# A change to a kernel

A Trainium2 kernel in raw Bass. Each change is traced through the code before it is run; then its result is given, and at the end why.

## The inputs

From the reference program:

~~~python
kernel_name = 'mk_decoder_preln_d1_seqx_r4_0e5453'
~~~

The reference program's inputs, by name, type and shape:

~~~text
x: float32 [8, 512, 256]
ctx_1024: float32 [8, 512, 256]
L0_attn_W_A: float32 [16, 256]
L0_attn_W_V: float32 [256, 256]
L0_attn_W_O: float32 [256, 256]
L0_attn_b_O: float32 [256]
L0_xattn_WK: float32 [256, 256]
L0_xattn_WV: float32 [256, 256]
L0_xattn_WQ: float32 [256, 256]
L0_ffn_router_w: float32 [256, 16]
L0_ffn_wg_r: float32 [16, 256, 64]
L0_ffn_wu_r: float32 [16, 256, 64]
L0_ffn_wd_r: float32 [16, 64, 256]
L0_ffn_wg_s: float32 [2, 256, 128]
L0_ffn_wu_s: float32 [2, 256, 128]
L0_ffn_wd_s: float32 [2, 128, 256]
~~~

## The kernel

This version passes the check below. Parts that the changes do not touch are left out, as marked.

~~~python
from contextlib import ExitStack
import concourse.bass as bass
from concourse import mybir
P = 128
ALU = mybir.AluOpType
ACT = mybir.ActivationFunctionType
AX = mybir.AxisListType
F32 = mybir.dt.float32
F16 = mybir.dt.float16
BF16 = mybir.dt.bfloat16
U32 = mybir.dt.uint32
I32 = mybir.dt.int32
B, S, E = 8, 512, 256
H, D = 16, 16
NE, MR = 16, 64
C = S // P
K2 = E // P
NSH = 2
PAIRS = NE * MR // P
MID = NSH + PAIRS
PAD = P
ZROW = PAD + S
# ... lines 23 to 30 left out
X_MIX = 64.0
X_QK = 1024.0
X_Q = 256.0
# ... lines 34 to 41 stand in the diff
CONTEXT_AT = {5: (4, (0, 1)), 6: (4, (2, 3)), 7: (5, (0, 1)), 8: (5, (2,))}
CONTEXT_BEFORE = {3: (3, (2,)), 4: (3, (3,))}
SAME_PAIR = {5: 2, 6: 4, 7: 6}
# ... lines 45 to 48 left out
    def __init__(self, sem, per_round, before=0):
        self.sem, self.per_round, self.before = sem, per_round, before
    def at(self, n, count):
        return n * self.per_round + (count + self.before)
class Banks:
    def __init__(self, order, banks, ready, taken):
        assert len(order) % 2 == 0
        self.order, self.banks = order, banks
        self.reached = {}
        n = len(order)
        self.ready, self.taken = Signal(ready, n, n), Signal(taken, n, n)
    def bank(self, use):
        return self.banks[self.order.index(use) % 2]
    def is_ready(self, it, use):
        return self.ready.at(it, self.order.index(use) + 1)
    def was_ready(self, it, use):
        return self.ready.at(it, self.order.index(use) + 1 - len(self.order))
    def is_taken(self, it, use):
        return self.taken.at(it, self.order.index(use) + 1)
    def is_free(self, it, use):
        return self.taken.at(it, self.order.index(use) - 1)
    def reach(self, eng, signal, it, use=None):
        key = (id(eng), signal is self.ready)
        at = self.reached.get(key, 0)
# ... lines 73 to 85 left out
def three_passes(pe, out, stationary, moving, start, stop, **kw):
    pe.matmul(out, stationary[0], moving[0], start=start, stop=False, **kw)
    pe.matmul(out, stationary[0], moving[1], start=False, stop=False, **kw)
    return pe.matmul(out, stationary[1], moving[0], start=False, stop=stop, **kw)
def decoder_layer(nc, x, xr, ctxT, wa, wv, wo, bo, wq, wk, wvx, rw, gu_s, wd_s, gu_r, wd_r, out):
    with ExitStack() as ctx:
        def sb(name, shape, dt=F32):
            return ctx.enter_context(nc.sbuf_tensor(name, shape, dt))
        def bank(name, shape=(P, 512), dt=F32):
            return ctx.enter_context(nc.psum_tensor(name, list(shape), dt))
        def sem(name):
            return ctx.enter_context(nc.semaphore(name))
        def sig(name, per_batch, before=0):
            return Signal(sem(name), per_batch, before)
# ... lines 100 to 106 left out
        w_r = sb("w_r", [P, 2, K2, NE], F16)
# ... lines 108 to 130 left out
        val = sb("val", [P, 2, C, E], F16)
        cT_in = sb("cT_in", [P, K2, S])
        cT = sb("cT", [P, 2, K2, S], F16)
        mix = sb("mix", [P, K2, 2, C, P], F16)
        mixT_by_k = sb("mixT", [P, K2, 2, S], F16)
        mixT = mixT_by_k[:].rearrange("p k a s -> p a k s")
        vx = sb("vx", [P, 2, C, E], F16)
        qT = sb("qT", [P, 2, K2, S], F16)
        x_res = sb("x_res", [P, C, E])
        h2 = sb("h2", [P, C, E])
        h2T = sb("h2T", [P, 2, K2, S], F16)
# ... lines 142 to 144 left out
        s_scaled = sb("s_scaled", [P, C])
        s_rsum = sb("s_rsum", [P, C])
        prob = sb("prob", [P, 2, S])
# ... lines 148 to 154 stand in the diff
        top_f = sb("top_f", [P, C, 2])
        l_shift = sb("l_shift", [P, C, NE])
        l_exp = sb("l_exp", [P, C, NE])
# ... lines 158 to 167 left out
        combT = sb("combT", [NE, S])
        gated = sb("gated", [P, SLOTS, S])
        mid = sb("mid", [P, 2, SLOTS, S], F16)
# ... lines 171 to 193 left out
        pieces += [(names.index("gu_r"), slice(k, k + 1), slice(at, at + NR // 2))
                   for k in range(K2) for at in range(0, NR, NR // 2)]
        pieces += [(names.index("wd_r"), slice(at, at + PAIRS // 2), slice(None)) for at in range(0, PAIRS, PAIRS // 2)]
        borrowed = {"gu_s": (x_out, 0), "wd_s": (h3, 0), "wo": (h3, 2), "wvx": (x_res, 0)}
        stage = sb("stage", [P, sum(k * n for name, _, _, k, n in loads if name not in borrowed)])
        staged, at = {}, 0
        for name, _, _, k, n in loads:
            if name in borrowed:
                buffer, c = borrowed[name]
                flat = buffer[:, c:c + k * n // E].rearrange("p c e -> p (c e)")
# ... lines 204 to 207 left out
        comb_rows = stage[:, 0:PAIRS * S].rearrange("p (q s) -> p q s", q=PAIRS)
        cT_ins = 4 * [cT_in[:], mid[:].rearrange("p a j s -> p (a j s)").bitcast(F32)[:, 0:K2 * S]
                  .rearrange("p (k s) -> p k s", k=K2)]
# ... lines 211 to 217 stand in the diff
                          q_v[1].rearrange("p (a c e) -> p a c e", a=2, c=C)))
        pairs += [pairs[2], pairs[4], pairs[4]]
        pairs[4] = (x_out[:].rearrange("p c e -> p (c e)").bitcast(F16).rearrange("p (a k s) -> p a k s", a=2, k=K2),
                    pairs[4][0].rearrange("p a k s -> p (a k s)").rearrange("p (a c e) -> p a c e", a=2, c=C))
        turned = Banks(TURNED, [bank(f"turned{k}") for k in range(2)], sem("turned_ready"), sem("turned_taken"))
        score = Banks(SCORE, [bank(f"score{k}") for k in range(2)], sem("score_ready"), sem("score_taken"))
        rows = Banks(ROWS, [bank(f"rows{k}") for k in range(2)], sem("rows_ready"), sem("rows_taken"))
        wide = bank("wide", [P, 2, 512])
        comb_dram = nc.dram_tensor("comb_scratch", [NE, S], F32, kind="Internal").ap()
        q_dram = nc.dram_tensor("q_scratch", [B, P, 2 * K2 * S], F16, kind="Internal").ap()
        v_dram = nc.dram_tensor("v_scratch", [B, P, 2 * C * E], F16, kind="Internal").ap()
        z_dram = nc.dram_tensor("z_scratch", [B, 2 * H, ZROW], F16, kind="Internal").ap()
# ... lines 230 to 243 left out
        ctx_stored = [sem(f"ctx_stored{n}") for n in range(B)]
# ... lines 245 to 253 left out
        h_ready = [sig(f"h_ready{n}", 1 if n == 1 else 2, 1) for n in range(3)]
# ... lines 255 to 264 left out
        h1T_hi = sig("h1T_hi", 2)
        h1p_hi = sig("h1p_hi", 1)
# ... lines 267 to 273 stand in the diff
        z_hi = sig("z_hi", 1)
        z_split = sig("z_split", 1)
# ... lines 276 to 303 left out
        def hold(eng, signal, value):
            eng.wait_ge(signal.sem, value)
            eng.sem_inc(held[eng.engine], 1)
        def backwards(row):
            return row.rearrange("p (c t) -> p c t", t=P)[:, :, ::-1]
        def parts(t, *index):
            return [t[(slice(None), a, *index)] for a in range(2)]
# ... lines 311 to 322 left out
        def gate_slot(j, late):
            if late and j >= NSH:
                return toep_flat[:, 0:PAIRS * 2 * S].bitcast(F32)[:, (j - NSH) * S:(j - NSH + 1) * S]
            return gated[:, j % SLOTS]
        def mid_slot(j, half, late):
            if late and j >= NSH:
# ... lines 329 to 334 stand in the diff
            return (pairs[n][1][:, half, 2 * (u - K2):2 * (u - K2) + 2].rearrange("p c e -> p (c e)"), X_VX / X_W)
        block = ctx.enter_context(nc.Block())
        @block.sync
        def _(sp):
            def load_x(b, turned_in=None):
                if turned_in is not None:
                    sp.wait_ge(turned.ready.sem, turned.is_ready(turned_in, "h1.1"))
                elif not isinstance(b, int) or b > 0:
                    sp.wait_ge(h1p_split.sem, h1p_split.at(b - 4, 1))
                rows_of = xr[b].rearrange("(c p) e -> p c e", p=P)
                first = isinstance(b, int) and b == 0
                if first:
                    sp.dma_start(x_in[:, 0:2], rows_of[:, 0:2]).then_inc(half_x[0], 16)
                some = slice(2, C) if first else slice(0, C)
                sp.dma_start(x_in[:, some], rows_of[:, some]).then_inc(x_loaded.sem, 16)
            def load_residual(b):
                if not isinstance(b, int) or b > 0:
                    sp.wait_ge(rows.taken.sem, rows.is_taken(b, "o2"))
                sp.dma_start(x_bo[:], x[b].rearrange("(c p) e -> p c e", p=P)).then_inc(xb_loaded.sem, 16)
            def move_mix(b):
                for g in range(K2):
                    hold(sp, mix_split, mix_split.at(b - 1, g + 1))
                    sp.dma_start(mixT_by_k[:, g].rearrange("p a (c s) -> p (a c) s", s=P),
                                 mix[:, g].rearrange("p a c e -> p (a c e)"), transpose=True).then_inc(mixT_moved[g].sem, 16)
            def move_h1(b):
                sp.wait_ge(rows.ready.sem, rows.is_ready(b - 1, "v2"))
# ... lines 361 to 366 stand in the diff
                sp.dma_start(cT_ins[n], ctxT[n].rearrange("(k p) s -> p k s", p=P)).then_inc(c_loaded[n], 16)
            def store_context(n):
                sp.wait_ge(ctx_taken.sem, ctx_taken.at(n, UNITS))
                for dram, buf, inner in ((q_dram, pairs[n][0], "p a k s -> p (a k s)"),
                                         (v_dram, pairs[n][1], "p a c e -> p (a c e)")):
                    sp.dma_start(dram[n], buf.rearrange(inner)).then_inc(ctx_stored[n], 16)
            def fetch_context(it, b):
                if isinstance(b, int):
                    sp.wait_ge(ctx_stored[b], 32)
                sp.wait_ge(turned.ready.sem, turned.is_ready(it, "p3"))
                sp.dma_start(qT[:].rearrange("p a k s -> p (a k s)"), q_dram[b]).then_inc(ctx_loaded.sem, 16)
                sp.dma_start(vx[:].rearrange("p a c e -> p (a c e)"), v_dram[b]).then_inc(ctx_loaded.sem, 16)
            def spread_comb(it, b):
                sp.wait_ge(turned.taken.sem, turned.is_taken(it, "combT"))
                sp.dma_start(comb_dram, combT[:]).then_inc(comb_stored.sem, 16)
# ... lines 382 to 415 left out
            def iteration(it, f, m, d, n, c=None):
# ... lines 417 to 466 left out
                        load_context(c + 1)
                if f and m:
# ... lines 469 to 474 stand in the diff
            iteration(0, True, False, False, True)
            iteration(1, True, True, False, True)
# ... lines 477 to 480 left out
        def _(pool):
# ... lines 482 to 495 left out
            pool.sem_inc(mid_split.sem, MID)
            def reciprocal_deviation(b, n, half=0):
                some = slice(2 * half, 2 * half + 2) if n == 2 else slice(0, C)
                hold(pool, aggr_done[n], aggr_done[n].at(b, half + 1))
                pool.tensor_scalar(var_eps[n][:, some], mean_var[n][:, some, 1], EPS, X_H ** -2, ALU.add,
                                   ALU.mult).then_inc(eps_added[n].sem, 1)
                pool.wait_ge(eps_added[n].sem, eps_added[n].at(b, half + 1))
                pool.tensor_tensor(rstd[n][:, some], var_eps[n][:, some], minus_half[:, some],
                                   ALU.pow).then_inc(rstd_done[n].sem, 1)
            def make_shift(b):
                pool.tensor_scalar(minus_mean[:, 2:C], mean_var[1][:, 2:C, 0], -1.0, None,
                                   ALU.mult).then_inc(mean_turned.sem, 1)
# ... lines 508 to 513 stand in the diff
                                   ALU.subtract).then_inc(mid_split.sem, 1)
            def finish(it, b):
                for j in range(MID):
# ... lines 517 to 523 left out
            def part_context_columns(n):
                for k in range(K2):
                    pool.wait_ge(c_hi.sem, c_hi.at(n, k + 1))
                    pool.tensor_tensor(cTs[n % 2][:, 1, k], cT_ins[n][:, k], cTs[n % 2][:, 0, k],
                                       ALU.subtract).then_inc(c_split.sem, 1)
            def iteration(it, f, m, d, n, c=None):
# ... lines 530 to 539 left out
                    part_context_columns(2)
                    part_context_columns(3)
                if m:
# ... lines 543 to 548 stand in the diff
                        part_context_columns(1)
                    if first and j in (0, 2):
                        part_context_columns(4 + j // 2)
                    if n and j == (4 if d else 5 if m else 1):
                        reciprocal_deviation(it + 1, 0)
                    if m and j == (7 if first else 5):
# ... lines 555 to 560 stand in the diff
                pool.wait_ge(aggr, 1)
                pool.sem_inc(held[pool.engine], 1)
                pool.tensor_scalar(var_eps[0][:, some], mean_var[0][:, some, 1], EPS, X_H ** -2, ALU.add,
                                   ALU.mult).then_inc(eps, 1)
                pool.wait_ge(eps, 1)
                pool.tensor_tensor(rstd[0][:, some], var_eps[0][:, some], minus_half[:, some],
# ... lines 567 to 569 left out
        def _(act):
            act.sem_inc(y_stored.sem, 16)
            def part_weights(some):
                for i in some:
# ... lines 574 to 576 left out
                    act.activation(dst[:, 0, k, at], staged[name][:, k, at], ACT.Copy, scale=X_W).then_inc(w_hi, 1)
            def part_product():
                for k in range(K2):
                    act.wait_ge(qk_product, k + 1)
                    act.activation(w_qk[:, 0, k], wide[:, k, 0:E], ACT.Copy,
                                   scale=X_QK / (X_W * X_W * 16)).then_inc(qk_hi, 1)
            def part_turned(it, b, dst, hi, use):
                for k in range(K2):
                    act.wait_ge(turned.ready.sem, turned.is_ready(it, f"{use}.{k}"))
                    act.activation(dst[:, 0, k], turned.bank(f"{use}.{k}")[:], ACT.Copy).then_inc(hi.sem, 1)
            def part_h1(b):
                act.wait_ge(h_ready[0].sem, h_ready[0].at(b, 2))
                if not isinstance(b, int) or b > 3:
# ... lines 590 to 595 stand in the diff
                for c in (2, 3):
                    last = act.activation(h2[:, c], x_res[:, c], ACT.Identity, bias=shift[:, c:c + 1],
                                          scale=rstd[1][:, c:c + 1])
                last.then_inc(h2_normed.sem, 1)
            def take_first_mix(g):
                act.wait_ge(mix_ready.sem, mix_ready.at(0, g + 1))
                act.activation(h2[:, :, P * g:P * g + P], wide[:, g].rearrange("p (c e) -> p c e", c=C), ACT.Copy,
                               scale=X_MIX / (X_Z * X_V)).then_inc(mix_taken, 1)
            def take_mix(b, g):
                act.wait_ge(mix_ready.sem, mix_ready.at(b, g + 1))
                act.activation(mix[:, g, 0].rearrange("p c e -> p (c e)"), wide[:, g], ACT.Copy,
                               scale=X_MIX / (X_Z * X_V)).then_inc(mix_hi.sem, 1)
            def part_values(it, b, c):
                act.wait_ge(rows.ready.sem, rows.is_ready(it, f"v{c}"))
                act.activation(val[:, 0, c:c + 2].rearrange("p c e -> p (c e)"), rows.bank(f"v{c}")[:], ACT.Copy,
                               scale=X_V / (X_H * X_W)).then_inc(val_hi.sem, 1)
            def part_context_columns(n):
# ... lines 613 to 615 left out
                for k in range(K2):
                    act.activation(cTs[n % 2][:, 0, k], cT_ins[n][:, k], ACT.Copy).then_inc(c_hi.sem, 1)
            def part_context(n, units):
                if n in SAME_PAIR and 0 in units:
                    act.wait_ge(ctx_stored[SAME_PAIR[n]], 32)
                for u in units:
                    act.wait_ge(ctx_ready.sem, ctx_ready.at(n, u + 1))
                    dst, scale = context_unit(n, u, 0)
                    act.activation(dst, wide[:, u % 2], ACT.Copy, scale=scale).then_inc(ctx_hi.sem, 1)
# ... lines 625 to 629 left out
            def part_prob(it, b, c):
                act.wait_ge(turned.ready.sem, turned.is_ready(it, f"pt{c}"))
# ... lines 632 to 634 left out
            def tanh(it, b, j, late=False):
                if not late or j < NSH:
                    act.wait_ge(mid_split.sem, mid_split.at(b, j + 1 - SLOTS))
                act.wait_ge(score.ready.sem, score.is_ready(it, f"g{j}"))
                act.activation(gate_slot(j, late), score.bank(f"g{j}")[:], ACT.Tanh,
                               scale=0.5 / (X_H * X_W)).then_inc(tanh_done.sem, 1)
            def part_mid(b, j, late=False):
                act.wait_ge(gated_done.sem, gated_done.at(b, j + 1))
                act.activation(mid_slot(j, 0, late), gate_slot(j, late), ACT.Copy).then_inc(mid_hi.sem, 1)
# ... lines 644 to 660 left out
            def part_z(b):
                if not isinstance(b, int) or b > 0:
                    act.wait_ge(z_stored.sem, z_stored.at(b, 0))
                act.wait_ge(score.taken.sem, score.is_taken(b, "z"))
                act.activation(z_parts[:, 0], z_exp[:], ACT.Copy, scale=z_rsum[:]).then_inc(z_hi.sem, 1)
            def keep_x(b):
                act.wait_ge(h_ready[2].sem, h_ready[2].at(b, 2))
                act.wait_ge(y_stored.sem, y_stored.at(b, 0))
                act.activation(x_out[:], x_res[:], ACT.Copy).then_inc(x_kept.sem, 1)
# ... lines 670 to 673 left out
            def iteration(it, f, m, d, n, c=None):
# ... lines 675 to 708 left out
                if c == 6:
                    act.wait_ge(ctx_stored[4], 32)
# ... lines 711 to 732 left out
                if m:
                    part_turned(it, it - 1, h2T, h2T_hi, "h2")
                if first:
                    part_context(3, (1,))
                if m:
# ... lines 738 to 743 stand in the diff
                        tanh(it, it - 2, j)
                    if d and j == MID - 1:
                        part_mid(it - 2, j - 1)
                    if first and j == AHEAD:
                        act.wait_ge(ctx_stored[1], 32)
                    if m and j < C + AHEAD:
                        part_prob(it, it - 1, j - AHEAD)
                        if first and j in CONTEXT_BEFORE:
# ... lines 752 to 757 stand in the diff
                        part_context_columns(4)
                    if first and j in CONTEXT_AT:
                        k, units = CONTEXT_AT[j]
# ... lines 761 to 770 stand in the diff
                    part_mid(it - 2, MID - 1)
                if n and d:
                    z_powers(it + 1)
                elif n:
                    part_turned(it, it + 1, h1T, h1T_hi, "h1")
            part_weights(range(2))
            part_turned(-1, 0, h1T, h1T_hi, "h1")
# ... lines 778 to 786 left out
        def _(dve):
            turned.begin(dve, turned.taken, "h1.0")
            for banks in (score, rows):
                dve.sem_inc(banks.taken.sem, len(banks.order))
            for n in range(3):
                dve.sem_inc(h_ready[n].sem, 1)
            dve.sem_inc(y_taken.sem, 4)
            def part_weights(some):
                for i in some:
# ... lines 796 to 798 left out
                    dve.scalar_tensor_tensor(dst[:, 1, k, at], staged[name][:, k, at], X_W, dst[:, 0, k, at],
                                             ALU.mult, ALU.subtract).then_inc(w_lo, 1)
            def part_product():
                for k in range(K2):
                    dve.wait_ge(qk_hi, k + 1)
                    dve.scalar_tensor_tensor(w_qk[:, 1, k], wide[:, k, 0:E], X_QK / (X_W * X_W * 16), w_qk[:, 0, k],
                                             ALU.mult, ALU.subtract).then_inc(qk_lo, 1)
# ... lines 806 to 809 left out
            def aggregate(b, n, last, half=0):
                last.then_inc(stats_done[n].sem, 1)
                hold(dve, stats_done[n], stats_done[n].at(b, half + 1))
                for c in range(2 * half, 2 * half + 2) if n == 2 else range(C):
# ... lines 814 to 821 stand in the diff
                                             ALU.subtract, ALU.mult)
                    if c % 2:
                        last.then_inc(h_ready[n].sem, 1)
            def part_turned(it, b, dst, hi, use):
                for k in range(K2):
                    turned.take(dve, it, f"{use}.{k}")
                    dve.wait_ge(hi.sem, hi.at(b, k + 1))
                    dve.tensor_tensor(dst[:, 1, k], turned.bank(f"{use}.{k}")[:], dst[:, 0, k],
                                      ALU.subtract).then_inc(turned.taken.sem, 1)
            def part_h1(b):
                dve.wait_ge(h1p_hi.sem, h1p_hi.at(b - 3, 1))
                hi, lo = (h1p[:, a].rearrange("p k c e -> p c k e") for a in range(2))
                dve.tensor_tensor(lo, x_in[:].rearrange("p c (k e) -> p c k e", k=K2), hi,
                                  ALU.subtract).then_inc(h1p_split.sem, 1)
            def part_mix(b, g):
                dve.wait_ge(mix_hi.sem, mix_hi.at(b - 1, g + 1))
                hi, lo = (mix[:, g, a].rearrange("p c e -> p (c e)") for a in range(2))
                dve.scalar_tensor_tensor(lo, wide[:, g], X_MIX / (X_Z * X_V), hi, ALU.mult,
                                         ALU.subtract).then_inc(mix_split.sem, 1)
            def z_max(b):
                score.take(dve, b, "z")
                dve.wait_ge(score.ready.sem, score.is_ready(b, "z"))
                dve.reduce_max(z_nmax[:], score.bank("z")[0:H, :], AX.X, negate=True).then_inc(z_maxed.sem, 1)
# ... lines 845 to 847 left out
            def part_values(it, b, c):
                rows.take(dve, it, f"v{c}")
                dve.wait_ge(val_hi.sem, val_hi.at(b, c // 2 + 1))
                dve.scalar_tensor_tensor(val[:, 1, c:c + 2].rearrange("p c e -> p (c e)"), rows.bank(f"v{c}")[:],
                                         X_V / (X_H * X_W), val[:, 0, c:c + 2].rearrange("p c e -> p (c e)"),
                                         ALU.mult, ALU.subtract).then_inc(rows.taken.sem, 1)
            def part_context(n, units):
                for u in units:
# ... lines 856 to 858 left out
                    dve.scalar_tensor_tensor(lo, wide[:, u % 2], scale, hi, ALU.mult,
                                             ALU.subtract).then_inc(ctx_taken.sem, 1)
            def score_max(it, b, c):
                score.take(dve, it, f"s{c}")
                dve.wait_ge(score.ready.sem, score.is_ready(it, f"s{c}"))
# ... lines 864 to 874 left out
            def part_prob(it, b, c):
# ... lines 876 to 878 left out
                dve.scalar_tensor_tensor(probT[:, 1, c % 2, 0:n], turned.bank(f"pt{c}")[:, 0:n], X_P,
                                         probT[:, 0, c % 2, 0:n], ALU.mult, ALU.subtract).then_inc(turned.taken.sem, 1)
            def attended(it, c):
                turned.take(dve, it, f"p{c}")
                dve.wait_ge(score.taken.sem, score.is_taken(it, f"s{c}"))
                dve.wait_ge(turned.ready.sem, turned.is_ready(it, f"p{c}"))
                dve.scalar_tensor_tensor(x_res[:, c], turned.bank(f"p{c}")[:, 0:E], s_rsum[:, c:c + 1], x_res[:, c],
                                         ALU.mult, ALU.add).then_inc(turned.taken.sem, 1)
            def open_gate(it, b, j, late=False):
# ... lines 888 to 893 left out
                dve.wait_ge(score.taken.sem, score.is_taken(it, f"g{j}"))
# ... lines 895 to 898 left out
            def pass_gate(it, b, j, late=False):
# ... lines 900 to 902 left out
                dve.wait_ge(rows.ready.sem, rows.is_ready(it, f"u{j}"))
# ... lines 904 to 907 left out
                dve.wait_ge(rows.taken.sem, rows.is_taken(it, f"u{j}"))
                dve.sem_inc(gated_done.sem, 1)
            def weigh_gate(it, b, j):
                loaded = comb_loaded[2 * (j - NSH) // PAIRS]
                dve.wait_ge(loaded.sem, loaded.at(b, 32))
                dve.wait_ge(rows.taken.sem, rows.is_taken(it, f"u{j}"))
# ... lines 914 to 941 left out
            def route(it, b):
                rows.take(dve, it, "logit")
                dve.wait_ge(rows.ready.sem, rows.is_ready(it, "logit"))
# ... lines 945 to 954 left out
                dve.tensor_tensor(e2_in[:], top[:, :, 1], top[:, :, 0], ALU.subtract).then_inc(shifted.sem, 1)
                dve.tensor_tensor(l_shift[:], logit[:], top[:, :, 0:1].to_broadcast([P, C, NE]),
                                  ALU.subtract).then_inc(shifted.sem, 1)
# ... lines 958 to 964 left out
            def part_z(b):
                dve.wait_ge(z_hi.sem, z_hi.at(b, 1))
                dve.scalar_tensor_tensor(z_parts[:, 1], z_exp[:], z_rsum[:], z_parts[:, 0], ALU.mult,
                                         ALU.subtract).then_inc(z_split.sem, 1)
# ... lines 969 to 988 left out
            def take_comb(it):
                turned.take(dve, it, "combT")
                dve.wait_ge(turned.ready.sem, turned.is_ready(it, "combT"))
                dve.tensor_copy(combT[:], turned.bank("combT")[0:NE, :]).then_inc(turned.taken.sem, 1)
# ... lines 993 to 998 left out
            def iteration(it, f, m, d, n, c=None):
# ... lines 1000 to 1053 left out
                if m:
                    dve.wait_ge(x_biased.sem, x_biased.at(it - 1, 1))
                    dve.wait_ge(x_kept.sem, x_kept.at(it - 2, 1))
                    for k in range(0, C, 2):
                        rows.take(dve, it, f"o{k}")
                        dve.wait_ge(rows.ready.sem, rows.is_ready(it, f"o{k}"))
# ... lines 1060 to 1133 left out
                            part_h1(it + 1)
                if not d:
                    for banks in (score, rows):
# ... lines 1137 to 1144 stand in the diff
                    score.reach(dve, score.taken, it)
                    z_max(it + 1)
                elif n:
                    part_turned(it, it + 1, h1T, h1T_hi, "h1")
                for banks in (turned, score) if d and not n else (turned,):
                    banks.reach(dve, banks.taken, it)
                if d and not (isinstance(it, int) and it == B):
                    add_y(it - 2)
            for half in range(2):
                loaded, stats_sem, aggr = half_x[0:3] if not half else (x_loaded.sem, stats_done[0].sem, aggr_done[0].sem)
                dve.wait_ge(loaded, 16)
                statistics(0, x_in, range(2 * half, 2 * half + 2)).then_inc(stats_sem, 1)
                dve.wait_ge(stats_sem, 1)
                dve.sem_inc(held[dve.engine], 1)
                for c in range(2 * half, 2 * half + 2):
                    last = dve.bn_aggr(mean_var[0][:, c], stats[0][:, c])
                last.then_inc(aggr, 1)
            for half in range(2):
                dve.wait_ge(rstd_done[0].sem if half else half_x[4], 1)
# ... lines 1164 to 1166 left out
                last.then_inc(h_ready[0].sem, 1)
# ... lines 1168 to 1180 left out
        def _(pe):
            turned.begin(pe, turned.ready, "h1.0")
            for banks in (score, rows):
                pe.sem_inc(banks.ready.sem, len(banks.order))
# ... lines 1185 to 1192 left out
            def turn_halves(it, use, src, made, b, second=None):
                pe.wait_ge(turned.taken.sem, turned.is_free(it, f"{use}.1"))
                turned.fill(pe, it, f"{use}.0")
                turned.reached[(id(pe), True)] = turned.order.index(f"{use}.1") + 1
                for c in range(C):
                    if c % 2 == 0:
                        if second and c:
                            pe.wait_ge(second.sem, second.at(b, 1))
                        else:
                            pe.wait_ge(made.sem, made.at(b, c // 2 + 1))
                    for k in range(K2):
                        last = pe.transpose(turned.bank(f"{use}.{k}")[:, P * c:P * c + P], src[:, c, P * k:P * k + P],
                                            ident[:])
                        if c == C - 1:
                            last.then_inc(turned.ready.sem, 1)
# ... lines 1208 to 1215 left out
            def project_mix(it, first):
                for use in ("o0", "o2"):
                    rows.fill(pe, it, use)
                    for k in range(K2):
                        if use == "o0" and first:
                            pe.wait_ge(turned.taken.sem, turned.is_taken(it, f"mix.{k}"))
# ... lines 1222 to 1229 left out
            def context(n, units):
                if 0 in units:
                    pe.wait_ge(c_split.sem, c_split.at(n, K2))
                for u in units:
                    if ctx_taken.at(n, u - 1) > 0:
                        pe.wait_ge(ctx_taken.sem, ctx_taken.at(n, u - 1))
                    for c in range(2):
                        for k in range(K2):
                            if u < K2:
                                if c:
                                    continue
                                last = three_passes(pe, wide[:, u], parts(w_qk, k, slice(P * u, P * u + P)),
                                                    parts(cTs[n % 2], k, slice(None)), start=(k == 0),
                                                    stop=(k == K2 - 1))
                            else:
                                at = P * (2 * (u - K2) + c)
                                last = three_passes(pe, wide[:, u % 2, E * c:E * c + E],
                                                    parts(cTs[n % 2], k, slice(at, at + P)),
                                                    parts(w_vx, k, slice(None)), start=(k == 0), stop=(k == K2 - 1))
# ... lines 1249 to 1259 stand in the diff
                score.fill(pe, b, "z")
                for k in range(K2):
                    last = three_passes(pe, score.bank("z")[0:H, :], parts(w_a, k, slice(None)),
                                        parts(h1T, k, slice(None)), start=(k == 0), stop=(k == K2 - 1))
                last.then_inc(score.ready.sem, 1)
            def toeplitz(it, b, g):
                first = isinstance(b, int) and b == 0
                if first and g == 0:
                    pe.wait_ge(first_toep_loaded, 32)
                elif first or g == 0:
                    pe.wait_ge(toep_loaded.sem, toep_loaded.at(b, 32))
                if g == 0:
                    pe.wait_ge(rows.taken.sem, rows.is_taken(it - 1, "v2"))
# ... lines 1273 to 1290 left out
            def turn_probs(it, b, c):
                turned.fill(pe, it, f"pt{c}")
                pe.wait_ge(prob_ready.sem, prob_ready.at(b, c + 1))
                for t in range(c + 1):
                    last = pe.transpose(turned.bank(f"pt{c}")[:, P * t:P * t + P], prob[:, c % 2, P * t:P * t + P],
                                        ident[:])
                last.then_inc(turned.ready.sem, 1)
            def attend(it, c):
                turned.fill(pe, it, f"p{c}")
                pe.wait_ge(turned.taken.sem, turned.is_taken(it, f"pt{c}"))
                for t in range(c + 1):
                    last = three_passes(pe, turned.bank(f"p{c}")[:, 0:E], parts(probT, c % 2, slice(P * t, P * t + P)),
                                        parts(vx, t, slice(None)), start=(t == 0), stop=(t == c))
                last.then_inc(turned.ready.sem, 1)
            def gate_up(it, j, late=False, some=slice(None)):
                halves = ((0, score, f"g{j}"), (P, rows, f"u{j}"))
# ... lines 1307 to 1315 stand in the diff
                pe.wait_ge(weighed.sem, weighed.at(it - 2, 8))
                for c in range(C):
                    last = pe.transpose(turned.bank("combT")[0:NE, P * c:P * c + P], comb[:, c], ident[:])
                last.then_inc(turned.ready.sem, 1)
            def down(b, j, late=False):
                pe.wait_ge(mid_split.sem, mid_split.at(b, j + 1))
                halves = [mid_slot(j, a, late) for a in range(2)]
                for c in range(C):
                    last = three_passes(pe, wide[:, c // 2, E * (c % 2):E * (c % 2) + E],
                                        [half[:, P * c:P * c + P] for half in halves], parts(w_d, j, slice(None)),
                                        start=(j == 0 and c % 2 == 0), stop=(j == MID - 1), skip_group_check=True)
                    if j == MID - 1 and c % 2:
                        last.then_inc(y_ready.sem, 1)
            def finish(it, b):
                gate_up(it, 0, late=True)
                gate_up(it, 1, late=True)
# ... lines 1332 to 1347 left out
            def iteration(it, f, m, d, n, c=None):
# ... lines 1349 to 1351 left out
                if f and m and (not d or c == 6):
                    pe.wait_ge(turned.taken.sem, turned.is_taken(it - 1, "h1.1"))
# ... lines 1354 to 1400 left out
                if m:
                    turn_halves(it, "h2", h2, h_ready[1], it - 1, h2_normed)
                if d:
                    gate_up(it, 2, some=slice(1, 2))
# ... lines 1405 to 1408 left out
                if m:
# ... lines 1410 to 1412 left out
                    pe.wait_ge(turned.taken.sem, turned.is_taken(it, "h2.1"))
                    scores(it, 0)
                    scores(it, 1)
# ... lines 1416 to 1426 stand in the diff
                        if at < C:
                            turn_probs(it, it - 1, at)
# ... lines 1429 to 1437 left out
                        context(*CONTEXT_AT[j])
                    if d and m and j <= C:
# ... lines 1440 to 1447 stand in the diff
                    down(it - 2, MID - 3)
                if n and d:
# ... lines 1450 to 1452 left out
                elif n:
                    pe.wait_ge(h_ready[0].sem, h_ready[0].at(it + 1, 2))
                    turn(it, "h1", x_in)
                if d:
                    down(it - 2, MID - 2)
# ... lines 1458 to 1461 left out
                if d:
                    down(it - 2, MID - 1)
# ... lines 1464 to 1476 left out
            pe.wait_ge(turned.taken.sem, turned.is_taken(-1, "h1.1"))
# ... lines 1478 to 1528 left out
~~~

## The check

Each version is built for the chip and then run in the instruction-level simulator with its race detector on. The run must end, and the outputs must be finite and agree with the reference within bounds. A version can fail by a data race, a semaphore race, a deadlock, NaN or inf, wrong values, a read of memory that it has not written, or a refusal by the build. The simulator fills memory that was never written with NaN and refuses most reads of bytes that still belong to an earlier tile.

## Change 1, to the kernel above

~~~diff
--- before.py
+++ after.py
@@ -34,8 +34,8 @@
 X_VX = 16.0
 X_P = 4096.0
 X_MID = 16.0
-TURNED = ["mix.0", "mix.1", "combT", "h2.0", "h2.1", "pt0", "pt1", "p0", "pt2", "p1", "pt3", "p2", "p3", "h3.0", "h3.1",
-          "h1.0", "h1.1", "none"]
+TURNED = ["mix.0", "mix.1", "combT", "h2.0", "h2.1", "pt0", "pt1", "p0", "pt2", "p1", "pt3", "p2", "p3",
+          "none", "h1.0", "h1.1"]
 SCORE = ["z", "g0", "g1", "g2", "s0", "s1", "g3", "s2", "g4", "s3", "g5", "g6", "g7", "g8", "g9", "none"]
 ROWS = ["logit", "v0", "v2", "u0", "o0", "o2", "u1", "u2", "u3", "u4", "u5", "u6", "u7", "u8", "u9", "none"]
 AHEAD = 3
@@ -148,7 +148,7 @@
         probT = sb("probT", [P, 2, 2, S], F16)
         h3 = sb("h3", [P, C, E])
         x_out = sb("x_out", [P, C, E])
-        h3T = sb("h3T", [P, 2, K2, S], F16)
+        h3T = sb("h3T", [P, 2, 2, K2, S // 2], F16)
         logit = sb("logit", [P, C, NE])
         top = sb("top", [P, C, 8])
         top_i = sb("top_i", [P, C, 8], U32)
@@ -211,7 +211,8 @@
         cT_ins[7] = cT_in[:]
         toep_flat = toep[:].rearrange("p a h s -> p (a h s)")
         cTs = [cT[:], w_q_k[:].rearrange("p w a k e -> p (w a k e)").rearrange("p (a k s) -> p a k s", a=2, k=K2)]
-        pairs = [(qT[:], vx[:]), (h3T[:], probT[:].rearrange("p a n (k e) -> p a (n k) e", e=E))]
+        h3T_flat = h3T[:].rearrange("p n a k s -> p (n a k s)")
+        pairs = [(qT[:], vx[:]), (h3T_flat.rearrange("p (a k s) -> p a k s", a=2, k=K2), probT[:].rearrange("p a n (k e) -> p a (n k) e", e=E))]
         for n in range(3):
             q_v = [stage[:, 1024 * (2 * n + i):1024 * (2 * n + i + 1)].bitcast(F16) for i in range(2)]
             pairs.append((q_v[0].rearrange("p (a k s) -> p a k s", a=2, k=K2),
@@ -267,7 +268,9 @@
         h1p_split = sig("h1p_split", 1)
         h1T_moved = sig("h1T_moved", 16)
         h2T_hi = sig("h2T_hi", 2)
-        h3T_hi = sig("h3T_hi", 2)
+        h3_hi = sig("h3_hi", 2)
+        h3_split = sig("h3_split", 2)
+        h3T_moved = [sig(f"h3T_moved{half}", 16) for half in range(2)]
         z_maxed = sig("z_maxed", 2)
         z_exped = sig("z_exped", 1)
         z_summed = sig("z_summed", 1)
@@ -329,6 +332,11 @@
                 at = PAIRS * 2 * S + ((j - NSH) * 2 + half) * S
                 return toep_flat[:, at:at + S]
             return mid[:, half, j % SLOTS]
+        def h3_parts(half):
+            at = 2 * K2 * 2 * P * half
+            return h2[:].rearrange("p c e -> p (c e)").bitcast(F16)[:, at:at + 2 * K2 * 2 * P]
+        def h3_rows(half, a):
+            return h3_parts(half).rearrange("p (a k c e) -> p a c k e", a=2, k=K2, c=2)[:, a]
         def context_unit(n, u, half):
             if u < K2:
                 return pairs[n][0][:, half, u], X_Q / X_QK
@@ -361,6 +369,14 @@
                 hold(sp, h1p_split, h1p_split.at(b - 3, 1))
                 sp.dma_start(h1T[:].rearrange("p a k (c s) -> p (a k c) s", s=P),
                              h1p[:].rearrange("p a k c e -> p (a k c e)"), transpose=True).then_inc(h1T_moved.sem, 16)
+            def move_h3(it, b, half, d):
+                if d:
+                    hold(sp, rows.ready, rows.is_ready(it, f"u{MID - 1}"))
+                else:
+                    sp.wait_ge(ctx_stored[1], 32)
+                hold(sp, h3_split, h3_split.at(b, half + 1))
+                sp.dma_start(h3T[:, half].rearrange("p a k (c s) -> p (a k c) s", s=P), h3_parts(half),
+                             transpose=True).then_inc(h3T_moved[half].sem, 16)
             def load_context(n):
                 if n >= 2:
                     sp.wait_ge(c_split.sem, c_split.at(n - 2 if n < B - 1 else n - 1, K2))
@@ -469,6 +485,9 @@
                     fetch_context(it, it)
                 if n and d:
                     move_h1(it + 1)
+                if m:
+                    for half in range(2):
+                        move_h3(it, it - 1, half, d)
                 if d:
                     sp.wait_ge(y_taken.sem, y_taken.at(it - 2, 2))
                     sp.dma_start(out[it - 2].rearrange("(c p) e -> p c e", p=P), x_out[:]).then_inc(y_stored.sem, 16)
@@ -508,6 +527,10 @@
                 pool.wait_ge(mean_turned.sem, mean_turned.at(b, 1))
                 pool.wait_ge(rstd_done[1].sem, rstd_done[1].at(b, 1))
                 pool.tensor_tensor(shift[:, 2:C], minus_mean[:, 2:C], rstd[1][:, 2:C], ALU.mult).then_inc(shift_made.sem, 1)
+            def part_h3(b, half):
+                pool.wait_ge(h3_hi.sem, h3_hi.at(b, half + 1))
+                pool.tensor_tensor(h3_rows(half, 1), h3[:, 2 * half:2 * half + 2].rearrange("p c (k e) -> p c k e", k=K2),
+                                   h3_rows(half, 0), ALU.subtract).then_inc(h3_split.sem, 1)
             def part_mid(b, j, late=False):
                 pool.wait_ge(mid_hi.sem, mid_hi.at(b, j + 1))
                 pool.tensor_tensor(mid_slot(j, 1, late), gate_slot(j, late), mid_slot(j, 0, late),
@@ -543,6 +566,8 @@
                     reciprocal_deviation(it - 1, 1)
                     make_shift(it - 1)
                 for j in range(MID):
+                    if d and m and j in (MID - 3, MID - 2):
+                        part_h3(it - 1, j - (MID - 3))
                     if d and j:
                         part_mid(it - 2, j)
                     if f and not m and j == 2:
@@ -555,6 +580,9 @@
                         reciprocal_deviation(it - 1, 2)
                     if m and j == (8 if first else 6):
                         reciprocal_deviation(it - 1, 2, 1)
+                if first:
+                    for half in range(2):
+                        part_h3(it - 1, half)
             for half in range(2):
                 some = slice(2 * half, 2 * half + 2)
                 aggr, eps, rstd_sem = half_x[2:] if not half else (aggr_done[0].sem, eps_added[0].sem, rstd_done[0].sem)
@@ -590,6 +618,10 @@
                     act.wait_ge(h1T_moved.sem, h1T_moved.at(b - 4, 16))
                 act.activation(h1p[:, 0].rearrange("p k c e -> p c k e"), x_in[:].rearrange("p c (k e) -> p c k e", k=K2),
                                ACT.Copy).then_inc(h1p_hi.sem, 1)
+            def part_h3(b, half):
+                act.wait_ge(h_ready[2].sem, h_ready[2].at(b, half + 1))
+                act.activation(h3_rows(half, 0), h3[:, 2 * half:2 * half + 2].rearrange("p c (k e) -> p c k e", k=K2),
+                               ACT.Copy).then_inc(h3_hi.sem, 1)
             def normalise_last(b, it):
                 act.wait_ge(shift_made.sem, shift_made.at(b, 1))
                 act.wait_ge(turned.ready.sem, turned.was_ready(it, "h2.1"))
@@ -738,6 +770,8 @@
                     exp_scores(it, it - 1, 0)
                     exp_scores(it, it - 1, 1)
                 for j in range(AHEAD, MID):
+                    if m and j == MID - 2:
+                        part_h3(it - 1, 0)
                     if d and j < MID - 1:
                         part_mid(it - 2, j - 1)
                     if d:
@@ -752,6 +786,8 @@
                             part_context(*CONTEXT_BEFORE[j])
                         if j - 1 < C:
                             exp_scores(it, it - 1, j - 1)
+                    if m and j == MID - 2:
+                        part_h3(it - 1, 1)
                     if n and d and j == 6:
                         part_h1(it + 1)
                     if first and j == AHEAD:
@@ -761,10 +797,6 @@
                         part_context(k, units)
                     if first and j == AHEAD + 1:
                         part_context_columns(5)
-                if d and m:
-                    act.wait_ge(rows.ready.sem, rows.is_ready(it, f"u{MID - 1}"))
-                if m:
-                    part_turned(it, it - 1, h3T, h3T_hi, "h3")
                 if first:
                     part_context(5, (3,))
                 if d:
@@ -814,8 +846,10 @@
                     last = dve.bn_aggr(mean_var[n][:, c], stats[n][:, c])
                 last.then_inc(aggr_done[n].sem, 1)
             def normalise(b, it, n, src, dst, half=0):
-                if n and not half:
-                    dve.wait_ge(turned.ready.sem, turned.was_ready(it, f"h{n + 1}.1"))
+                if n == 1:
+                    dve.wait_ge(turned.ready.sem, turned.was_ready(it, "h2.1"))
+                elif n and not half and (not isinstance(b, int) or b > 0):
+                    dve.wait_ge(h3_split.sem, h3_split.at(b, 0))
                 dve.wait_ge(rstd_done[n].sem, rstd_done[n].at(b, half + 1))
                 for c in range(2 * half, 2 * half + 2) if n else range(C):
                     last = dve.tensor_scalar(dst[:, c], src[:, c], mean_var[n][:, c, 0:1], rstd[n][:, c:c + 1],
@@ -1137,8 +1171,6 @@
                         banks.reach(dve, banks.taken, it)
                 else:
                     rows.reach(dve, rows.taken, it)
-                if m:
-                    part_turned(it, it - 1, h3T, h3T_hi, "h3")
                 if first:
                     part_context(5, (3,))
                 if n and d:
@@ -1249,11 +1281,14 @@
                     last.then_inc(ctx_ready.sem, 1)
             def logits(it):
                 rows.fill(pe, it, "logit")
-                pe.wait_ge(turned.taken.sem, turned.is_taken(it - 1, "h3.1"))
                 for q in range(C):
+                    if q % 2 == 0:
+                        moved = h3T_moved[q // 2]
+                        pe.wait_ge(moved.sem, moved.at(it - 2, 16))
                     for k in range(K2):
                         last = three_passes(pe, rows.bank("logit")[:, NE * q:NE * q + NE],
-                                            parts(h3T, k, slice(P * q, P * q + P)), parts(w_r, k, slice(None)),
+                                            [h3T[:, q // 2, a, k, P * (q % 2):P * (q % 2) + P] for a in range(2)],
+                                            parts(w_r, k, slice(None)),
                                             start=(k == 0), stop=(k == K2 - 1))
                 last.then_inc(rows.ready.sem, 1)
             def z_product(b):
@@ -1307,9 +1342,9 @@
                 for at, banks, use in halves[::-1] if j == AHEAD and not late else halves[some]:
                     banks.fill(pe, it, use)
                     for k in range(K2):
-                        last = three_passes(pe, banks.bank(use)[:],
+                        last = three_passes(pe, banks.bank(use)[:].rearrange("p (n s) -> p n s", n=2),
                                             parts(w_gu, k, slice(2 * P * j + at, 2 * P * j + at + P)),
-                                            parts(h3T, k, slice(None)), start=(k == 0), stop=(k == K2 - 1))
+                                            [h3T[:, :, a, k] for a in range(2)], start=(k == 0), stop=(k == K2 - 1))
                     last.then_inc(banks.ready.sem, 1)
             def turn_comb(it):
                 turned.fill(pe, it, "combT")
@@ -1416,11 +1451,7 @@
                 if c == 6:
                     pe.wait_ge(w_lo, len(pieces))
                 for j in range(AHEAD, MID):
-                    if d and m and j == MID - 1:
-                        gate_up(it, j, some=slice(0, 1))
-                        turn_halves(it, "h3", h3, h_ready[2], it - 1)
-                        gate_up(it, j, some=slice(1, 2))
-                    elif d:
+                    if d:
                         gate_up(it, j)
                     if m:
                         at = j - AHEAD
@@ -1440,8 +1471,6 @@
                         down(it - 2, j - 1)
                     if d and (C + 1 if m else AHEAD) < j < MID - 1:
                         down(it - 2, j - 2)
-                if m and not d:
-                    turn_halves(it, "h3", h3, h_ready[2], it - 1)
                 if first:
                     context(5, (3,))
                 if d and m:
~~~

### Trace

1. Hunks, in order.
 - TURNED drops h3.0/h3.1 and moves "none" to index 13, with h1.0/h1.1 last: 16 uses instead of 18, two banks.
 - h3T becomes [P, 2, 2, K2, 256], same bytes. pairs[1] views it flat.
 - Semaphores: h3T_hi goes; h3_hi, h3_split and two h3T_moved arrive.
 - h3_parts/h3_rows view h2 as F16.
 - SP gains move_h3, two DMA transposes from h2 to h3T.
 - Pool gains part_h3 (low part), at j=7 and 8, or after the loop when first.
 - ACT gains part_h3 (high part) around j=8, and loses the u9 wait and part_turned of h3.
 - DVE normalise changes its waits; part_turned of h3 goes.
 - PE logits waits h3T_moved. logits and gate_up index h3T in halves. Both h3 turn_halves calls go.

2. Bank order. The new indices are p3=12, none=13, h1.0=14, h1.1=15; the length is even, as asserted. `is_free` for h1.0 asks for 13 takes, so p3, the previous user of bank 0, is out. For h1.1 it asks for 14, which includes "none". Does PE wait for ever on that one? DVE's `turned.take(dve, it, "h1.0")` comes before its wait on hi and is where a skipped use would be counted; the body of `reach` is left out. The wrap: mix.0 asks for `at(it,-1)` = 16*it+15, with h1.0 taken, also in bank 0. Start: `begin(..., "h1.0")` is by name, and iteration -1 ends on 16 = n. After h1.1 nothing remains for the closing reach; taking h1.1 straight after h1.0 is already a case with nothing skipped.

3. Layout of the parts. h2 holds 4*256 F32 = 2048 F16. h3_parts(0) is elements 0..1023 and h3_parts(1) is 1024..2047. `"p (a k c e) -> p a c k e"` then `[:, a]` gives [P, c=2, k=2, 128], matching `h3[:, 2*half:2*half+2]` viewed "p c (k e) -> p c k e". The DMA reads 8 blocks of 128 columns in order (a,k,c) and writes h3T[:, half] as "(a k c) s". So h3T[:, half, a, k, 128*c+s] is row s of chunk 2*half+c, feature block k. It is 2-byte, SBUF to SBUF, 128 partitions, on SP: the Trainium skill's page on DMA allows a transpose from HWDGE under those terms. Every new transpose is on SP's stream, so the skill's warning on two streams is not met by them.

4. Consumers. logits uses half q//2, columns 128*(q%2), a [128,128] slice: chunk q. gate_up's moving operand `h3T[:, :, a, k]` is [P,2,256], 512 columns in chunk order, and its output view is [P,2,256] of one 2 KiB bank. Values agree with the old split: high is a copy, low is h3 minus high. Neither new operand on Pool is in PSUM.

5. Is h3T overwritten while gate_up of batch it-2 reads it? For d, `hold(sp, rows.ready, rows.is_ready(it, f"u{MID - 1}"))` stands first. For j=9 the halves are g9 then u9, so u9's increment follows every gate_up of that iteration. Matmuls complete in program order, as the skill states. For it=1 h3T still holds pairs[1]; `sp.wait_ge(ctx_stored[1], 32)` covers both stores. SAME_PAIR and the pairs list give that pair to n=1 only.

6. Is h2 free when ACT writes the parts? ACT waits h_ready[2]. DVE raises it after `attended`, which waits turned.ready for p0 onwards, later in PE order than the h2 transposes.

7. Is h2 rewritten too early in the next iteration? `normalise` for n=1 waits for the previous h2.1, which is not the DMA. But DVE first waits `rows.is_ready(it, "o0")`. logit precedes o0 in ROWS, and logits waited both h3T_moved values for it-2, that is, the preceding m iteration's DMAs. ACT's normalise_last waits shift_made, which comes from Pool after DVE's statistics. The order is therefore complete through PE.

8. h3 itself. DVE waits `h3_split.at(b, 0)` = 2b: Pool's two reads per earlier batch are done, and each Pool read waited for ACT's read. At b=0 nothing has been split yet, and the wait is skipped. The staged weights that borrow h3 are read by DVE itself, and by ACT before `w_hi`; those waits are partly left out.

9. Counts. h3T_moved[half] gets 16 per batch; logits(it) asks 16*(it-2)+16. For it=2 that is 16, and for it=9 it is 128, after 8 DMAs. The DMA for b+1 of one half needs h_ready for b+1, which follows logits on b, so no two are in flight on one semaphore. h3_hi: Pool asks 2b+half+1, and ACT runs half 0 then 1.

10. Deadlock in the middle trips (d and m). ACT, j=8: part_h3(0), part_mid(7), tanh(8), part_h3(1); j=9: tanh(9), part_mid(8), then part_mid(9). Pool, j=7: part_h3(0), part_mid(7); j=8: part_h3(1), part_mid(8). The two orders agree. Pool's reciprocal_deviation for n=2 is at j=5 and 6, before its new waits. tanh(9) asks for 10-SLOTS splits; even with two slots that is parts 0..7, before which Pool needs only part_h3(0). The requirement left is on DVE: normalise of half 0 before open_gate(8), half 1 before open_gate(9). Those DVE lines are left out. The old PE waited for both halves before u9, so both came before pass_gate(9) already.

11. Deadlock at it=1. ACT waits both halves at j=8, before `CONTEXT_AT[8]`, which is (5,(2,)). DVE must finish normalise of half 1 before its own part_context(5,(2,)), and that loop is left out. Pool's half 1 is at j=8 and does not wait on that context. Pool's part_h3 comes after its loop, so it blocks nothing there. SP waits at the end, and what follows is `out` for d only.

12. SP in later trips. move_h3 waits for u9 and Pool; then comes the store of batch it-2. Could u9 or the split need that store? keep_x waits `y_stored.at(b, 0)`, the stores up to batch b-1; DVE's `x_kept.at(it-2, 1)` therefore needs batch it-3's store, issued in iteration it-1. There is no cycle.

13. Removed waits. logits loses turned.taken of h3.1, which also ordered PE behind DVE's weight work. `rows.fill(pe, it, "logit")` with is_free = at(it,-1) still stands behind DVE's rows.reach late in iteration 1, or its last rows takes. ACT's lost u9 wait guarded its own write of h3T, which is now SP's and guarded in step 5. In `finish`, gate_up(it,0) stands first; logit precedes u0 in ROWS, so logits with its wait has to come before.

14. Weighing. Layout, counts, reuse of h2, h3 and h3T, and the shortened bank order all close, partly on lines left out. The riskiest new access is the DMA's late read of h2 against the next normalise into h2; the wait on h3T_moved in logits, followed by o0, closes it. The remaining risk is DVE's unprinted place of normalise against gates 8 and 9 and context 5, which would be a deadlock. The forecast is a pass.

Verdict before the run: it passes the check (chance of passing: 71 in 100).

### Result

The version passed the check. It also gave the right result on a Trainium2 chip.

## Why change 1 passed

A near version deadlocked:

~~~text
DeadlockException: Deadlock detected!
simulate(): machine quiescent with 58 timeline(s) still parked — deadlock:
  core 0 I-116: parked on SemWait { wait: SyncWait { sync_type: semaphore, id: 180, ant_name: Some("ctx_taken"), wait_mode: sem_ge_imm, wait_value: Some(24), wait_reg: None }, receive_overhead_ns: 0 }
  core 0 I-1984: parked on SemWait { wait: SyncWait { sync_type: semaphore, id: 163, ant_name: Some("rstd_done2"), wait_mode: sem_ge_imm, wait_value: Some(1), wait_reg: None }, receive_overhead_ns: 7 }
[cut]
~~~

From that version to this one:

~~~diff
--- before.py
+++ after.py
@@ -567,5 +567,5 @@
                     make_shift(it - 1)
                 for j in range(MID):
-                    if m and j in (MID - 3, MID - 2):
+                    if d and m and j in (MID - 3, MID - 2):
                         part_h3(it - 1, j - (MID - 3))
                     if d and j:
@@ -581,4 +581,7 @@
                     if m and j == (8 if first else 6):
                         reciprocal_deviation(it - 1, 2, 1)
+                if first:
+                    for half in range(2):
+                        part_h3(it - 1, half)
             for half in range(2):
                 some = slice(2 * half, 2 * half + 2)
~~~

The weakest place is iteration 1 on Pool, where `first` moves the second deviation to j=8: `if m and j == (8 if first else 6): reciprocal_deviation(it - 1, 2, 1)`. In the loop body `part_h3` stands at the top of each j, ahead of those deviations. ACT's `part_h3(b, half)` waits `h_ready[2].at(b, half + 1)`, DVE raises that only after `rstd_done[2]`, and Pool makes `rstd_done[2]`.

The near version ran `part_h3` in iteration 1 at j=7 and 8. At j=7 Pool waits for `h3_hi` of half 0; that needs `rstd_done[2]` of half 0, which the same Pool stream issues further down at j=7. The queue is in order, so it can never get there.

The message fits: I-1984 is parked on `rstd_done2` at 1, the first such signal. `ctx_taken` at 24 is six contexts of four units, the end of context 5, so that waiter is most likely a consequence.

The passing lines are `if d and m and j in (MID - 3, MID - 2):` together with `if first:` after the loop, when both deviations have been issued. In later trips the deviations are at j=5 and 6, ahead of j=7 and 8. The rule, from the code and the message: a producer must precede, on its own engine, any wait that depends on it.

The trace in hindsight. Steps 10 and 11 decided it: deviations at 5 and 6 before the waits at 7 and 8, and "Pool's part_h3 comes after its loop, so it blocks nothing there".

Step 11 is right in "Pool's half 1 is at j=8 and does not wait on that context", which speaks of the deviation, but it does not say that half 0's deviation is at j=7, below the top of that j, which is why `part_h3` could not stay at the top of j=7 and 8 in this trip.

Step 13 leaned on the order in `finish`, and steps 2, 8, 10 and 11 on left-out bodies. The pass settles for the simulator the doubts about DVE's place of normalise; the chip run gave the right result too.

To carry over. When work that waits on another engine is added to an unrolled loop, check for each special first trip that the signals it depends on are issued earlier on the same engine.
